# A change to a kernel

A Trainium2 kernel in raw Bass. Each change is traced through the code before it is run; then its result is given, and at the end why.

## The inputs

From the reference program:

~~~python
kernel_name = 'mk_prb_d1_jaxref_r4_d96c4e'
~~~

The reference program's inputs, by name, type and shape:

~~~text
L0_attn_x: float32 [8, 512, 256]
L0_attn_Wg: float32 [256, 256]
L0_attn_bg: float32 [256]
L0_attn_Wv: float32 [256, 256]
L0_attn_bv: float32 [256]
L0_attn_Wd: float32 [256, 256]
L0_attn_bd: float32 [256]
L0_ffn_Wg: float32 [8, 256]
L0_ffn_bg: float32 [8]
L0_ffn_bias: float32 [8]
L0_ffn_W1: float32 [8, 1024, 256]
L0_ffn_b1: float32 [8, 1024]
L0_ffn_W2: float32 [8, 256, 1024]
L0_ffn_b2: float32 [8, 256]
L0_ffn_Ws1: float32 [1024, 256]
L0_ffn_bs1: float32 [1024]
L0_ffn_Ws2: float32 [256, 1024]
L0_ffn_bs2: float32 [256]
~~~

## The kernel

This version passes the check below. Parts that the changes do not touch are left out, as marked.

~~~python
from contextlib import ExitStack, contextmanager
import concourse.bass as bass
from concourse import mybir
F32, F16, I32, U32 = mybir.dt.float32, mybir.dt.float16, mybir.dt.int32, mybir.dt.uint32
ALU, ACT, AX = mybir.AluOpType, mybir.ActivationFunctionType, mybir.AxisListType
RMAX, RADD = bass.bass_isa.ReduceOp.max, bass.bass_isa.ReduceOp.add
P = 128
SEQS, SEQ, D, H, E = 8, 512, 256, 1024, 8
TOKENS = SEQS * SEQ
TPB = SEQ // P
KD, KH = D // P, H // P
ROWS, MID, LOW = 256, 128, 64
# ... lines 13 to 18 left out
NW = E + 1
HALF = KD * H
WSET = 4 * HALF
GATES = 3 * D
GCOL = GATES + E
XSCALE = 256.0
TOP = 2.0 ** 14
EXPONENT = 0x7F800000
SMALLEST = float(48 << 23)
EPS = 1e-5
SATURATED = 17.5
RING = 4
AHEAD = 3
PROJ = 6
WIDE = 2
WARM = 24
EVENTS = PROJ + KH
EV_A, H_A, S_A = SEQS * EVENTS, SEQS * KH, 2 * SEQS
# ... lines 37 to 43 stand in the diff
TAIL = SLOTS - FIXED
class Slot:
    def __init__(self, n, c, rows, kth, unit, got, added):
        self.n, self.c, self.rows, self.kth, self.unit = n, c % DEEP, rows, kth, unit
# ... lines 48 to 60 left out
class Tally:
    def __init__(self, eng, sem):
        self.eng, self.sem, self.base, self.k = eng, sem, 0, 0
    def mark(self, ins):
        ins.then_inc(self.sem, 1)
        self.k += 1
    def settle(self):
        self.eng.wait_ge(self.sem, self.base + self.k)
# ... lines 69 to 77 left out
def layer(nc, x, w1, w2, gates, b1, b2, gbias, sbias, out):
    ctx = ExitStack()
    with ctx:
        def sb(name, shape, dt):
            return ctx.enter_context(nc.sbuf_tensor(name, shape, dt))
        def sem(name):
            return ctx.enter_context(nc.semaphore(name))
        xhl_dram = nc.dram_tensor("xhl_rows", (TOKENS + ROWS, 2 * D), F16, kind="Internal").ap()
        list_dram = nc.dram_tensor("lists", (LIST, 2), U32, kind="Internal").ap()
        W = sb("W", [P, NW * WSET], F16)
        PT = sb("PT", [P, NW, NPAR], F32)
# ... lines 89 to 92 left out
        arena = sb("arena", [P, 7680], F32)
# ... lines 94 to 98 left out
        before = sb("before", [P, P], F16)
# ... lines 100 to 108 left out
        xT = [r[:, :].rearrange("p (q n) -> p q n", q=4) for r in rows]
# ... lines 110 to 118 left out
        xt = [arena[:, 2048 + i * 1024:3072 + i * 1024] for i in range(2)]
# ... lines 120 to 123 left out
        graw = arena[:, 4096:4096 + KD * GCOL]
# ... lines 125 to 133 left out
        gw_flat = W[:, last:last + 2 * KD * GCOL].rearrange("p (s n) -> p s n", s=2)
        gw = W[:, last:last + 2 * KD * GCOL].rearrange("p (s c n) -> p s c n", s=2, c=KD)
        at = last + 2 * KD * GCOL
        xhl = W[:, at:at + 4 * SEQ].rearrange("p (t n) -> p t n", t=TPB)
        xs = W[:, at + 4 * SEQ:at + 8 * SEQ].bitcast(F32)
# ... lines 139 to 142 left out
        stats = small[:, 0:24].rearrange("p (t n) -> p t n", t=TPB)
        mv = small[:, 24:32].rearrange("p (t n) -> p t n", t=TPB)
        ve, rs, neghalf, half = small[:, 32:36], small[:, 36:40], small[:, 40:44], small[:, 44:46]
        ssq, total, bound, root = small[:, 234:238], small[:, 48:50], small[:, 50:51], small[:, 52:54]
        pw, scl = small[:, 56:59], small[:, 64:66]
        a_gate, a_half = small[:, 72:73], small[:, 73:74]
        b1max, b1red = small[:, 80:89], small[:, 90:99]
        gb, gb2 = small[:, 100:108], small[:, 108:116]
# ... lines 151 to 155 left out
        item_at, item_at_i = rt[:, 488:488 + TAIL], rt[:, 504:504 + TAIL].bitcast(I32)
# ... lines 157 to 160 left out
        scratch = small[:, 172:173]
# ... lines 162 to 168 left out
        shift = rt[:, 524:528]
# ... lines 170 to 187 left out
        ps_t = bank[6]
        ps_t16 = ps_t[:, :].bitcast(F16)
        ps_low16 = ps_e[3][:, :].bitcast(F16)
        ps_l = bank[7]
# ... lines 192 to 198 stand in the diff
        stage_used = [[sem(f"stage_used{l}{part}") for part in range(2)] for l in range(2)]
        gw_ok = sem("gw_ok")
        ssq_ok, norm_ok, scale_ok, whi_ok = sem("ssq_ok"), sem("norm_ok"), sem("scale_ok"), sem("whi_ok")
        var_ok, rs_ok, xs_ok, xhi_ok, xhl_ok = (sem(n) for n in ("var_ok", "rs_ok", "xs_ok", "xhi_ok", "xhl_ok"))
        b1_ok, b1_red, iota_ok, bias_half = sem("b1_ok"), sem("b1_red"), sem("iota_ok"), sem("bias_half")
        xhl_out = sem("xhl_out")
        xT_ps, xT_ok = sem("xT_ps"), sem("xT_ok")
        logit_ps, top_ok, tanh_ok, mask_ok, rank_ps = (
            sem(n) for n in ("logit_ps", "top_ok", "tanh_ok", "mask_ok", "rank_ps"))
        place_ok, entry_ok = sem("place_ok"), sem("entry_ok")
        list_out = [sem(f"list_out{i}") for i in range(2)]
        ev_ps, ev_act = sem("ev_ps"), sem("ev_act")
        hhl_ok, y_ps, y_ok = sem("hhl_ok"), sem("y_ps"), sem("y_ok")
        dec_ok = sem("dec_ok")
        scan_ok, scanT_ps, r_ok = sem("scan_ok"), sem("scanT_ps"), sem("r_ok")
        o_out = sem("o_out")
        route_ok = sem("route_ok")
        rows_list_in = [sem(f"rows_list_in{i}") for i in range(DEEP)]
        adds_list_in = [sem(f"adds_list_in{i}") for i in range(DEEP)]
        b2_in = [sem(f"b2_in{i}") for i in range(DEEP)]
        rows_in = [sem(f"rows_in{i}") for i in range(DEEP)]
        low_w1_in, low_w2_in, mid_w1_in = (sem(n) for n in ("low_w1_in", "low_w2_in", "mid_w1_in"))
        yT_ok, yT_ps, add_ok = sem("yT_ok"), sem("yT_ps"), sem("add_ok")
        rowsT_ps, rowsT_ok = sem("rowsT_ps"), sem("rowsT_ok")
        par_in = [sem(f"par_in{i}") for i in range(DEEP)]
        add_out = [sem(f"add_out{i}") for i in range(2)]
        dve_own, pool_own = sem("dve_own"), sem("pool_own")
        block = ctx.enter_context(nc.Block())
        x_v = x.rearrange("(b t p) d -> b p t d", t=TPB, p=P)
        xhl_v = xhl_dram[0:TOKENS].rearrange("(b t p) d -> b p t d", t=TPB, p=P)
        out_v = out[0:TOKENS].rearrange("(b t p) d -> b p t d", t=TPB, p=P)
        w1_v = w1.rearrange("e (c p) h -> e p c h", p=P)
        w2_v = w2.rearrange("e (j p) d -> e p j d", p=P)
        def chunks(ap, n):
            return ap.rearrange("p (t n) -> p t n", t=n)
        @block.sync
        def _(sp):
            def load_x(b):
                sp.dma_start(chunks(xt[b % 2], TPB), x_v[b]).then_inc(x_in[b % 2], 16)
            def load_w(layer_, part, n):
                c = (KD, KH)[layer_] // 2
# ... lines 240 to 251 stand in the diff
            sp.dma_start(bs2[:, :], b2[0].partition_broadcast(P)).then_inc(bs2_in, 16)
            load_x(1)
            for l in range(2):
                for part in range(2):
# ... lines 256 to 258 left out
            sp.dma_start(list_v[0:P], spare).then_inc(spare_out, 16)
            sp.dma_start(list_v[P:LIST // ROWS], spare[0:LIST // ROWS - P]).then_inc(spare_out, 16)
            sp.dma_start(xhl_dram[TOKENS:].rearrange("(p t) d -> p (t d)", t=2),
                         zeros.bitcast(F16)).then_inc(spare_out, 16)
            sp.dma_start(out[TOKENS:].rearrange("(p t) d -> p (t d)", t=2), zeros).then_inc(spare_out, 16)
            def store_xhl(b):
                sp.wait_ge(xhl_ok, b + 1)
                sp.dma_start(xhl_v[b], xhl).then_inc(xhl_out, 16)
            def store_base(b):
                sp.wait_ge(y_ok, 2 * b + 2 + 2)
                sp.dma_start(out_v[b], chunks(acc, TPB)).then_inc(o_out, 16)
            def next_weights(n, l, part):
                sp.wait_ge(stage_used[l][part], n if n > 2 else 1)
                load_w(l, part, n)
            store_xhl(0)
            for b in range(SEQS):
# ... lines 275 to 286 left out
                if b == SEQS - 1:
                    sp.wait_ge(route_ok, 1)
                    first_at = sp.value_load(slot_at[0:1, 0:1], min_val=0, max_val=LIST - ROWS)
                    for u in range(2):
                        sp.wait_ge(list_out[u], SEQS // 2 * 2 * TPB * 16)
                    sp.wait_ge(spare_out, 64)
                    def set_of(s):
                        return sp.value_load(slot_set[0:1, bass.ds(s.column, 1)], min_val=0, max_val=NW - 1)
                    def load_list(s, to, landed, a=None):
                        if a is None:
                            a = sp.value_load(slot_at[0:1, bass.ds(s.column, 1)], min_val=0, max_val=LIST - s.rows)
                        sp.dma_start(to[s.c][0:s.parts, 0:s.tiles, :], list_dram[bass.ds(a, s.rows), :].rearrange(
                            "(p t) c -> p t c", t=s.tiles)).then_inc(landed[s.c], 16)
                    def set_values(s):
                        w = set_of(s)
                        sp.dma_start(par[s.c][:, :].unsqueeze(1), PT[:, bass.ds(w, 1), :]).then_inc(par_in[s.c], 16)
                        sp.dma_start(b2rows[s.c][:, :].unsqueeze(1), b2[bass.ds(w, 1), :].partition_broadcast(
                            P)).then_inc(b2_in[s.c], 16)
                    for n in range(DEEP):
                        load_list(order(n), slot_rows, rows_list_in, None if n else first_at)
# ... lines 307 to 313 stand in the diff
                sp.wait_ge(rows_in[s.c], s.got)
                load_list(s4, slot_rows, rows_list_in)
            def values_of(s, s2):
                if s.n < 2:
# ... lines 318 to 325 left out
            def low_weights(s, l, used):
                if s.kth == 0:
                    for part in range(2):
                        sp.wait_ge(stage_used[l][part], NW)
# ... lines 330 to 367 left out
        def _(pool):
            own = Tally(pool, pool_own)
            def made(ins):
# ... lines 371 to 384 left out
            def rstd(b):
                pool.wait_ge(var_ok, b + 1)
                made(pool.tensor_tensor(out=rs, in0=ve, in1=neghalf, op=ALU.pow))
                own.settle()
                pool.tensor_tensor(out=shift, in0=shift, in1=rs, op=ALU.mult).then_inc(rs_ok, 1)
            def fill_entries(b):
                u = b % 2
                if b >= 2:
                    pool.wait_ge(list_out[u], b // 2 * 2 * TPB * 16)
                for k in range(2):
                    v = entry[u][:, :].rearrange("p (k t c) -> p k t c", k=2, c=2)[:, k, :, 0]
                    pool.tensor_copy(v, token[:, b * TPB:(b + 1) * TPB]).then_inc(entry_ok, 1)
# ... lines 397 to 419 left out
            pool.nop().then_inc(iota_ok, 1)
            fill_entries(0)
            pool.wait_ge(b1_ok, 1)
            pool.partition_all_reduce(b1red, b1max, P, RMAX).then_inc(b1_red, 1)
            pool.wait_ge(spare_out, 64)
# ... lines 425 to 451 left out
            def scatter_add(s):
                if s.n:
                    pool.wait_ge(add_out[1 - s.u], order(s.n - 1).added)
                for t in range(s.tiles):
# ... lines 456 to 459 left out
                    pool.indirect_dma_start(
                        out, bass.IndirectOffsetOnAxis(ap=slot_adds[s.c][0:s.parts, t, 0:1], axis=0),
                        y_sb[s.u][0:s.parts, t * D:(t + 1) * D], None, compute_op=ALU.add).then_inc(add_out[s.u], 16)
# ... lines 463 to 473 left out
        def _(act):
            A = nc.scalar.activation
            def squares(n, l, part):
                if isinstance(n, int) and n < 2:
                    act.wait_ge((w_in, early_in)[n][l][part], 16)
                else:
                    act.wait_ge(w_in[l][part], n * 16)
                if (l, part) == (0, 0):
                    act.wait_ge(norm_ok, n + 1)
                o = n * WSET + l * 2 * HALF + part * HALF // 2
                if isinstance(n, int) and n == NW - 1:
                    o = (at + 4 * SEQ if l == 0 else n * WSET) + part * HALF // 2
                ins = A(W[:, bass.ds(o, HALF // 2)], landing(n, l)[:, part * HALF // 2:(part + 1) * HALF // 2],
                        ACT.Square, accum_out=ssq[:, 2 * l + part:2 * l + part + 1])
                if (l, part) == (1, 1):
                    ins.then_inc(ssq_ok, 1)
            def high_part(n, l, part):
                if (l, part) == (0, 0):
                    act.wait_ge(scale_ok, n + 2)
                    A(scratch_a, half[:, 0:1], ACT.Copy)
                o = n * WSET + l * 2 * HALF + part * HALF // 2
                ins = A(W[:, bass.ds(o, HALF // 2)], landing(n, l)[:, part * HALF // 2:(part + 1) * HALF // 2],
                        ACT.Copy, scale=scl[:, l:l + 1])
                ins.then_inc(whi_ok, 1)
            def x_high(b):
                act.wait_ge(xs_ok, b + 1)
                A(xhl[:, :, 0:D], chunks(xs, TPB), ACT.Copy).then_inc(xhi_ok, 1)
            def x_T(b, u, i):
                act.wait_ge(xT_ps, b * 2 + i + 1)
                turned = ps_low16 if isinstance(b, int) and (b, i) == (0, 1) else ps_t16
                A(xT[u][:, 2 * i:2 * i + 2, :], chunks(turned, 2), ACT.Copy).then_inc(xT_ok, 1)
            def score(b):
                act.wait_ge(top_ok, b + 1)
                A(top_t, small[:, 200:208], ACT.Tanh, scale=0.5).then_inc(tanh_ok, 1)
            def projection(b, u, i):
# ... lines 509 to 514 left out
                A((sg[ch], tv[ch], dec)[g], ps_e[(2 * u + i) % RING][:, :], ACT.Tanh,
                  bias=sbt[:, 2 * g + ch:2 * g + ch + 1], scale=(a_half, a_gate, a_half)[g]).then_inc(ev_act, 1)
            def gelu_wide(b, u, i):
                act.wait_ge(ev_ps, b * EVENTS + PROJ + i + 1)
                act.wait_ge(hhl_ok, b * KH + i + 1 + RING - WIDE)
                A(h32w[i % WIDE], ps_e[(2 * u + PROJ + i) % RING][:, :], ACT.Gelu, bias=PT[:, 0, 4 + i:5 + i],
                  scale=PT[:, 0, 0:1]).then_inc(ev_act, 1)
            def gelu(s, i, first=False):
                act.wait_ge(ev_ps, s.unit + i + EV_A + 1)
                act.wait_ge(hhl_ok, H_A + RING if first and i < RING else s.unit + i + H_A + 1)
                k, p, e = i % RING, par[s.c], KH // s.units
                r = s.rows if e > 1 else ROWS
                for jj in range(e):
                    c = slice(jj * r, (jj + 1) * r)
                    ins = A(h32[k][:, c], ps_e[k][:, c], ACT.Gelu, bias=p[:, 4 + e * i + jj:5 + e * i + jj],
                            scale=p[:, 0:1])
                ins.then_inc(ev_act, 1)
            def rows_T(s):
                act.wait_ge(rowsT_ps, s.n + 1)
                A(xgT_flat[s.u][:, 0:4 * s.rows], ps_t16[:, 0:4 * s.rows], ACT.Copy).then_inc(rowsT_ok, 1)
            def decay(b, ch):
                act.wait_ge(ev_act, RING + b * EVENTS + 3 * ch + 3)
                A(dec, dec, ACT.Identity, bias=half[:, 0:1], scale=0.499).then_inc(dec_ok, 1)
            def normed(b, u):
                act.wait_ge(rs_ok, b + 1)
                act.wait_ge(xhl_ok, b)
                for t in range(TPB):
                    ins = A(xs[:, t * D:(t + 1) * D], xt[u][:, t * D:(t + 1) * D], ACT.Identity, bias=shift[:, t:t + 1],
                            scale=rs[:, t:t + 1])
                ins.then_inc(xs_ok, 1)
            def opening():
                for i in range(2):
                    projection(0, 0, i)
                for part in range(2):
                    high_part(0, 0, part)
                projection(0, 0, 2)
                decay(0, 0)
# ... lines 552 to 572 stand in the diff
                high_part(1, 0, 0)
                gelu_wide(0, 0, 6)
                high_part(1, 0, 1)
                gelu_wide(0, 0, 7)
                high_part(1, 1, 0)
                x_T(1, 1, 0)
                high_part(1, 1, 1)
                x_T(1, 1, 1)
            def sequence(b, u, last_=False):
                for i in range(PROJ):
# ... lines 583 to 585 left out
                    if i == 1:
                        if last_:
                            score(b)
                        squares(b + 1, 0, 0)
                    if i == 4:
                        if not last_:
                            score(b)
                        squares(b + 1, 0, 1)
                if last_:
                    act.wait_ge(xhl_out, 16 * SEQS)
                for i in range(KH):
                    gelu_wide(b, u, i)
                    if i in ((1, 2) if last_ else (0, 1)):
                        squares(b + 1, 1, i - last_)
                    if i == 1 and not last_:
                        normed(b + 1, 1 - u)
                    if i == 2 and not last_:
                        act.wait_ge(xhl_out, b * 16 + 16)
                        x_high(b + 1)
                    if 0 <= i - 3 < 4:
                        high_part(b + 1, (i - 3) // 2, (i - 3) % 2)
                if last_:
                    rows_T(order(0))
                else:
                    for i in range(2):
# ... lines 611 to 627 stand in the diff
            opening()
            with act.Fori(0, SEQS // 2 - 1) as it:
                for v in range(2):
                    sequence(it * 2 + 1 + v, (1 + v) % 2)
            sequence(SEQS - 1, 1, last_=True)
            def slot(s, turn1=None, turn2=None, first=False):
                act.wait_ge(par_in[s.c], (s.n - s.c) * 4 + 16)
                for j in range(KH):
                    gelu(s, j, first)
# ... lines 637 to 654 left out
        def _(dve):
            own = Tally(dve, dve_own)
            V = nc.vector
            def seq(ins):
                own.mark(ins)
                own.settle()
            def scales(n):
                dve.wait_ge(norm_ok, 1 if n is None else n + 2)
                sums = ps_y[0][:, 0:4] if n is None or isinstance(n, int) and n == 0 else ps_l[:, 128:132]
                if isinstance(n, int) and n == 0:
                    dve.wait_ge(b1_red, 1)
                root_i, pw_i, scl_i = root.bitcast(I32), pw[:, 2:3].bitcast(I32), scl.bitcast(I32)
# ... lines 667 to 677 stand in the diff
                own.mark(V.tensor_scalar(set_[:, 0:1], root[:, 0:1], 2.0 ** 63 / (TOP * XSCALE), None, ALU.mult))
                seq(V.tensor_scalar(pw_i, bound.bitcast(I32), EXPONENT, None, ALU.bitwise_and))
                own.mark(V.tensor_scalar(set_[:, 1:2].bitcast(I32), pw_i, -1.0, float(268 << 23), ALU.mult, ALU.add))
# ... lines 681 to 687 stand in the diff
                ins = V.scalar_tensor_tensor(out=W[:, bass.ds(o + HALF, HALF // 2)],
                                             in0=landing(n, l)[:, part * HALF // 2:(part + 1) * HALF // 2],
                                             scalar=scl[:, l:l + 1], in1=W[:, bass.ds(o, HALF // 2)], op0=ALU.mult,
                                             op1=ALU.subtract)
                ins.then_inc(stage_used[l][part], 1)
            def variances(b, u):
                dve.wait_ge(x_in[u], (b - u) * 8 + 16)
                for t in range(TPB):
                    own.mark(V.bn_stats(stats[:, t, :], xt[u][:, t * D:(t + 1) * D]))
                own.settle()
                V.memset(scratch, 0.0)
                for t in range(TPB):
                    own.mark(V.bn_aggr(mv[:, t, :], stats[:, t, :]))
                own.settle()
# ... lines 702 to 707 stand in the diff
                                ALU.subtract).then_inc(xhl_ok, 1)
            def scan_input(b, ch):
                dve.wait_ge(ev_act, b * EVENTS + 3 * ch + 2 + RING)
                own.mark(V.scalar_tensor_tensor(out=sg[ch], in0=sg[ch], scalar=1.0, in1=tv[ch], op0=ALU.add,
                                                op1=ALU.mult))
            def scan(b, ch):
                own.settle()
                dve.wait_ge(dec_ok, b * 2 + ch + 1)
                V.tensor_tensor_scan(tv[ch], dec, sg[ch], 0.0, ALU.mult, ALU.add).then_inc(scan_ok, 1)
            def residual(b, u, i):
                dve.wait_ge(scanT_ps, b * 2 + i + 1 + 2)
                c = slice(i * 512, (i + 1) * 512)
                V.scalar_tensor_tensor(out=acc[:, c], in0=ps_t[:, :], scalar=0.5, in1=xt[u][:, c], op0=ALU.mult,
                                       op1=ALU.add).then_inc(r_ok, 1)
            def shared_result(b, i):
                dve.wait_ge(y_ps, (b + 1) * KH + RING)
                c = slice(i * 512, (i + 1) * 512)
                V.scalar_tensor_tensor(out=acc[:, c], in0=ps_y[i][:, :], scalar=PT[:, 0, 2:3], in1=acc[:, c],
                                       op0=ALU.mult, op1=ALU.add).then_inc(y_ok, 1)
            def best_two(b, part):
                if part == 0:
                    dve.wait_ge(logit_ps, b + 1)
                    both_parts = ps_l[:, 0:64].rearrange("p (t s e) -> p t s e", s=2, e=E)
                    seq(V.scalar_tensor_tensor(out=z, in0=both_parts[:, :, 1, :],
                                               scalar=a_gate, in1=gb.unsqueeze(1).to_broadcast([P, TPB, E]),
                                               op0=ALU.mult, op1=ALU.add))
                    seq(V.scalar_tensor_tensor(out=z, in0=both_parts[:, :, 0, :], scalar=a_gate, in1=z,
                                               op0=ALU.mult, op1=ALU.add))
                    seq(V.tensor_scalar(z, z, SATURATED, None, ALU.min))
                elif part in (1, 3):
                    k, src = part // 2, (z, z2)[part // 2]
                    seq(V.tensor_reduce(top_z[:, k, :], src, AX.X, ALU.max))
                    seq(V.tensor_tensor(eq, src, top_z[:, k, :].unsqueeze(2).to_broadcast([P, TPB, E]),
                                        ALU.is_equal))
                    seq(V.tensor_tensor(key, eq, desc, ALU.mult))
                else:
                    k = part // 2 - 1
                    seq(V.tensor_reduce(best, key, AX.X, ALU.max))
                    seq(V.tensor_tensor(oh[:, k], key, best.unsqueeze(2).to_broadcast([P, TPB, E]), ALU.is_equal))
                    if k == 0:
                        seq(V.scalar_tensor_tensor(out=z2, in0=oh[:, 0], scalar=-1e30, in1=z, op0=ALU.mult,
                                                   op1=ALU.add))
                    else:
                        V.tensor_tensor(mask.rearrange("p (t e) -> p t e", e=E), oh[:, 0], oh[:, 1],
                                        ALU.add).then_inc(top_ok, 1)
            def places(b, u):
                dve.wait_ge(rank_ps, b + 1)
                ranks = ps_l[:, 64:96].rearrange("p (t e) -> p t e", e=E)
                seq(V.tensor_tensor(pos, ranks, carry.unsqueeze(1).to_broadcast([P, TPB, E]), ALU.add))
                own.mark(V.tensor_tensor(carry, carry, ps_l[:, 96:104], ALU.add))
                seq(V.tensor_tensor(ohp, oh, pos.unsqueeze(1).to_broadcast([P, 2, TPB, E]), ALU.mult))
                seq(V.tensor_reduce(place_f, ohp, AX.X, ALU.add))
                dve.wait_ge(entry_ok, b * 2 + 2)
                own.mark(V.tensor_copy(place[u][:, :], place_f))
                dve.wait_ge(tanh_ok, b + 1)
                v = entry[u][:, :].bitcast(F32).rearrange("p (n c) -> p n c", c=2)[:, :, 1:2]
                V.tensor_scalar(v, top_t.unsqueeze(2), 0.5, 0.5, ALU.mult, ALU.add).then_inc(place_ok, 1)
            def split(v, hi, lo, p):
                seq(V.tensor_scalar(hi, v, p[:, 1:2], None, ALU.mult))
                V.scalar_tensor_tensor(out=lo, in0=v, scalar=p[:, 1:2], in1=hi, op0=ALU.mult,
                                       op1=ALU.subtract).then_inc(hhl_ok, 1)
            def split_wide(b, i):
                dve.wait_ge(ev_act, b * EVENTS + PROJ + i + 1 + RING)
                dve.wait_ge(y_ps, b * KH + i + 1 + RING - WIDE)
                split(h32w[i % WIDE], hhlw[i % WIDE][:, 0, :], hhlw[i % WIDE][:, 1, :], PT[:, 0, :])
            def split_h(s, i, first=False):
                dve.wait_ge(ev_act, s.unit + i + EV_A + 1 + RING)
                dve.wait_ge(y_ps, H_A + RING if first and i < RING else s.unit + i + H_A + 1)
# ... lines 776 to 810 stand in the diff
                        best_two(b, part)
                for part in range(2):
                    low_part(b, 1, part)
                    if last_ and part == 0:
                        places(b, u)
                if not last_:
                    shared_result(b - 1, 0)
                    shared_result(b - 1, 1)
                    for part in range(5):
                        best_two(b, part)
                scan_input(b, 0)
                scan(b, 0)
                if last_:
                    shared_result(b - 1, 0)
                    shared_result(b - 1, 1)
                scan_input(b, 1)
                if not last_:
# ... lines 828 to 873 left out
            def late_tables(part):
# ... lines 875 to 935 left out
                else:
                    seq(V.tensor_tensor(sets[:, tail], sets[:, tail], item_sets, ALU.add))
                    own.mark(V.tensor_scalar(slot_set[:, tail], sets[:, tail], float(E - 1), 1.0, ALU.min, ALU.add))
                    own.settle()
# ... lines 940 to 943 left out
            for e in range(E):
                own.mark(V.memset(desc[:, :, e], float(E - e)))
                own.mark(V.memset(ebase[:, e:e + 1], float(e * TOKENS)))
                own.mark(V.memset(carry[:, e:e + 1], float(e * TOKENS)))
            own.mark(V.memset(one, 1.0))
            own.mark(V.memset(scratch, 0.0))
# ... lines 950 to 970 stand in the diff
                for v in range(2):
                    sequence(it * 2 + 2 + v, v)
            sequence(SEQS - 2, 0)
            sequence(SEQS - 1, 1, last_=True)
            shared_result(SEQS - 1, 0)
            shared_result(SEQS - 1, 1)
            def turn(s):
                dve.wait_ge(y_ps, s.unit + s.units + H_A + RING)
                V.tensor_scalar(yT, ps_y[s.u][:, 0:KD * LOW], par[s.c][:, 2:3], None, ALU.mult).then_inc(yT_ok, 1)
# ... lines 980 to 1042 left out
        def _(pe):
            T = nc.tensor
            PASSES = ((0, 0), (0, 1), (1, 0))
            def x_transposes(b, i, to=ps_t16):
                for q in range(2):
                    for t in range(TPB):
                        c = (2 * i + q) * P
                        ins = T.transpose(to[:, q * SEQ + t * P:q * SEQ + (t + 1) * P], xhl[:, t, c:c + P],
                                          ident[:, :])
                ins.then_inc(xT_ps, 1)
            def norm_sum(n, sums):
                pe.wait_ge(ssq_ok, n + 2)
                T.matmul(sums, onesf[:, :], ssq, start=True, stop=True).then_inc(norm_ok, 1)
            def logits(b, u, first):
                pe.wait_ge(xT_ok, b * 2 + 2)
                if not first:
                    pe.wait_ge(place_ok, b)
                for t in range(TPB):
                    for n in range(2 * KD):
                        c, xp = n // 2, n % 2
                        ins = T.matmul(ps_l[:, 2 * t * E:(2 * t + 2 - xp) * E], xT[u][:, 2 * xp + c, t * P:(t + 1) * P],
                                       gw[:, 0:2 - xp, c, GATES:GCOL], start=n == 0, stop=n == 2 * KD - 1,
                                       skip_group_check=True)
                ins.then_inc(logit_ps, 1)
            def ranks(b):
                pe.wait_ge(top_ok, b + 1)
                for v in range(TPB + 1):
                    n = min(TPB + 1 - v, TPB) * E
                    ins = T.matmul(ps_l[:, 64 + v * E:64 + v * E + n], (ones if v else before)[:, :],
                                   mask[:, 0:n], start=v == 0, stop=v == TPB, skip_group_check=True)
                ins.then_inc(rank_ps, 1)
            def scan_transposes(b, i):
                for t in range(2 * i, 2 * i + 2):
                    for ch in range(KD):
                        o = (t % 2) * D + ch * P
                        ins = T.transpose(ps_t[:, o:o + P], tv[ch][:, t * P:(t + 1) * P], identf[:, :])
                ins.then_inc(scanT_ps, 1)
            def projection(b, u, i):
                ch, g = divmod(i, 3)
                pe.wait_ge(ev_act, b * EVENTS + i + 1)
                for n in range(3 * KD):
                    c, (xp, wp) = n // 3, PASSES[n % 3]
                    o = g * D + ch * P
                    ins = T.matmul(ps_e[(2 * u + i) % RING][:, :], gw[:, wp, c, o:o + P], xT[u][:, 2 * xp + c, :],
                                   start=n == 0, stop=n == 3 * KD - 1)
                ins.then_inc(ev_ps, 1)
            def weights(w, o, n):
                return W[:, o:o + n] if w is None else W[:, bass.ds(w + o, n)]
            def layer1(ev, bank_, rhs, j, w):
                pe.wait_ge(ev_act, ev + 1)
                for n in range(3 * KD):
                    c, (wp, xp) = n // 3, PASSES[n % 3]
                    ins = T.matmul(bank_, weights(w, wp * HALF + c * H + j * P, P), rhs[:, 2 * xp + c, :],
                                   start=n == 0, stop=n == 3 * KD - 1)
                ins.then_inc(ev_ps, 1)
            def layer2(h, banks, j, w):
                for t in range(2 * len(banks)):
                    for hp, wp in PASSES:
                        ins = T.matmul(banks[t // 2][:, (t % 2) * D:(t % 2 + 1) * D], h[:, hp, t * P:(t + 1) * P],
# ... lines 1102 to 1104 left out
                ins.then_inc(y_ps, 1)
            def make(b, u, k):
                if k < PROJ:
                    projection(b, u, k)
                else:
                    layer1(b * EVENTS + k, ps_e[(2 * u + k) % RING][:, :], xT[u], k - PROJ, None)
            def first_layer(s, i, w):
# ... lines 1112 to 1116 left out
                from_, landed = (low_w1, low_w1_in) if s.rows == LOW else (mid_w1, mid_w1_in)
                if i == 0:
                    pe.wait_ge(landed, s.kth * 16 + 16)
                pe.wait_ge(ev_act, s.unit + i + EV_A + 1)
                for jj in range(2):
                    for n in range(3 * KD):
                        c, (wp, xp) = n // 3, PASSES[n % 3]
                        o = wp * HALF + c * H + (2 * i + jj) * P
                        ins = T.matmul(ps_e[i][:, jj * s.rows:(jj + 1) * s.rows], from_[:, o:o + P], rhs[:, 2 * xp + c, :],
                                       start=n == 0, stop=n == 3 * KD - 1)
                ins.then_inc(ev_ps, 1)
            def second_layer(s, j, w):
# ... lines 1129 to 1136 left out
                for c in range(KD if s.rows == LOW else 1):
                    for jj in range(2):
                        for hp, wp in PASSES:
# ... lines 1140 to 1145 left out
                            ins = T.matmul(to, left, right, start=(j, c, jj, hp, wp) == (0, 0, 0, 0, 0),
                                           stop=(j, jj, hp, wp) == (s.units - 1, 1, 1, 0), skip_group_check=True)
                ins.then_inc(y_ps, 1)
            def turn_back(s):
                pe.wait_ge(yT_ok, s.kth + 1)
                for c in range(KD):
                    ins = T.transpose(ps_l[0:LOW, c * P:(c + 1) * P], yT[:, c * LOW:(c + 1) * LOW], identf[:, :])
                ins.then_inc(yT_ps, 1)
            def row_transposes(s):
# ... lines 1155 to 1157 left out
                for q in range(4):
                    for t in range(s.tiles):
                        o = (q * s.tiles + t) * r
                        ins = T.transpose(ps_t16[:, o:o + r], xg[s.c][0:r, t, q * P:(q + 1) * P], ident[0:r, 0:r])
                ins.then_inc(rowsT_ps, 1)
            def weight_set(s):
# ... lines 1164 to 1178 stand in the diff
                        make(b, u, PROJ + i + AHEAD)
                    if i == KH - 1 and last_:
                        pe.wait_ge(route_ok, 1)
                        w = weight_set(order(0))
                        pe.wait_ge(r_ok, b * 2 + 2)
# ... lines 1184 to 1208 stand in the diff
                    for part in range(2):
                        pe.wait_ge(stage_used[0][part], NW)
                    pe.wait_ge(rowsT_ok, 1)
                    for j in range(AHEAD):
                        first_layer(order(0), j, w)
                    for part in range(2):
                        pe.wait_ge(stage_used[1][part], NW)
# ... lines 1216 to 1220 left out
                T.matmul(ps_e[2][:, 0:P], ones[:, :], ones[:, :], start=True, stop=True)
            pe.wait_ge(xhi_ok, 1)
            x_transposes(0, 0)
            pe.wait_ge(xhl_ok, 1)
# ... lines 1225 to 1231 stand in the diff
                    sequence(it * 2 + 1 + v, (1 + v) % 2)
            sequence(SEQS - 1, 1, last_=True)
            def slot(s, nxt, w, turn1=None, turn2=None, back=None):
                w_next = None
                for j in range(s.units):
                    i = j + AHEAD
# ... lines 1238 to 1265 left out
def kernel(**inputs):
# ... lines 1267 to 1270 left out
    b1 = np.concatenate([a["ffn_bs1"][None], a["ffn_b1"]])
# ... lines 1272 to 1288 left out
~~~

## The check

Each version is built for the chip and then run in the instruction-level simulator with its race detector on. The run must end, and the outputs must be finite and agree with the reference within bounds. A version can fail by a data race, a semaphore race, a deadlock, NaN or inf, wrong values, a read of memory that it has not written, or a refusal by the build. The simulator fills memory that was never written with NaN and refuses most reads of bytes that still belong to an earlier tile.

## Change 1, to the kernel above

~~~diff
--- before.py
+++ after.py
@@ -37,7 +37,7 @@
 UNITS = {ROWS: KH, MID: KH // 2, LOW: KH // 2}
 COLUMN = {ROWS: 0, MID: NA, LOW: NA + NB}
 assert [SIZES.count(r) for r in (ROWS, MID, LOW)] == [NA, NB, NC]
-PER = 46
+PER = 45
 NPAR = 12
 SPREAD = {None: (10, 11, 13, 14, 16, 18, 20), SEQS - 2: (9, 10, 11, 12, 13, 14, 15), SEQS - 1: (3, 4, 5, 5, 6, 7, 8)}
 FIXED = NA - 1
@@ -192,7 +192,9 @@
         x_in = [sem(f"x_in{i}") for i in range(2)]
         w_in = [[sem(f"w_in{l}{part}") for part in range(2)] for l in range(2)]
         early_in = [[sem(f"early_in{l}{part}") for part in range(2)] for l in range(2)]
-        gate_in, tab_in, bs2_in = sem("gate_in"), sem("tab_in"), sem("bs2_in")
+        gate_in = [sem(f"gate_in{c}") for c in range(KD)]
+        b1_in, tab_in, bs2_in = sem("b1_in"), sem("tab_in"), sem("bs2_in")
+        x_half_in, xhi_half, ghi_half, set_ok = (sem(n) for n in ("x_half_in", "xhi_half", "ghi_half", "set_ok"))
         const_ok = sem("const_ok")
         spare_ok = sem("spare_ok")
         spare_out = sem("spare_out")
@@ -240,12 +242,14 @@
                 sp.dma_start(chunks(landing(n, layer_)[:, part * HALF // 2:(part + 1) * HALF // 2], c),
                              (w1_v, w2_v)[layer_][n][:, part * c:(part + 1) * c, :]).then_inc(
                                  (early_in if n == 1 else w_in)[layer_][part], 16)
-            load_x(0)
-            sp.dma_start(chunks(graw, KD), gates.rearrange("(c p) n -> p c n", p=P)).then_inc(gate_in, 16)
+            for i, landed in enumerate((x_half_in, x_in[0])):
+                sp.dma_start(chunks(xt[0], TPB)[:, 2 * i:2 * i + 2, :], x_v[0][:, 2 * i:2 * i + 2, :]).then_inc(landed, 16)
+            for c in range(KD):
+                sp.dma_start(graw[:, c * GCOL:(c + 1) * GCOL], gates[c * P:(c + 1) * P, :]).then_inc(gate_in[c], 16)
+            sp.dma_start(PT[:, :, 4:NPAR], b1).then_inc(b1_in, 16)
             for l in range(2):
                 for part in range(2):
                     load_w(l, part, 0)
-            sp.dma_start(PT[:, :, 4:NPAR], b1).then_inc(tab_in, 16)
             sp.dma_start(gb, gbias[0].partition_broadcast(P)).then_inc(tab_in, 16)
             sp.dma_start(gb2, gbias[1].partition_broadcast(P)).then_inc(tab_in, 16)
             sp.dma_start(sbt, sbias).then_inc(tab_in, 16)
@@ -307,7 +311,7 @@
                     for n in range(2):
                         load_list(order(n), slot_adds, adds_list_in)
                         if n == 0:
-                            sp.wait_ge(scale_ok, NW + 1)
+                            sp.wait_ge(set_ok, NW)
                         set_values(order(n))
                     store_base(b)
             def rows_list(s, s4):
@@ -552,21 +556,22 @@
                 projection(0, 0, 3)
                 projection(0, 0, 4)
                 high_part(0, 1, 0)
+                act.wait_ge(spare_out, 64)
+                act.wait_ge(set_ok, 1)
+                gelu_wide(0, 0, 0)
                 projection(0, 0, 5)
                 high_part(0, 1, 1)
-                act.wait_ge(spare_out, 64)
-                gelu_wide(0, 0, 0)
+                gelu_wide(0, 0, 1)
                 decay(0, 1)
                 score(0)
                 squares(1, 0, 0)
-                gelu_wide(0, 0, 1)
+                gelu_wide(0, 0, 2)
                 squares(1, 0, 1)
-                gelu_wide(0, 0, 2)
-                normed(1, 1)
                 gelu_wide(0, 0, 3)
                 squares(1, 1, 0)
+                squares(1, 1, 1)
                 gelu_wide(0, 0, 4)
-                squares(1, 1, 1)
+                normed(1, 1)
                 act.wait_ge(xhl_out, 16)
                 x_high(1)
                 gelu_wide(0, 0, 5)
@@ -611,17 +616,24 @@
                         x_T(b + 1, 1 - u, i)
             nc.scalar.preload_act_table(ACT.Gelu)
             act.nop().then_inc(ev_act, RING)
-            act.wait_ge(gate_in, 16)
-            for part in range(2):
-                c = slice(part * GCOL, (part + 1) * GCOL)
-                A(gw_flat[:, 0, c], graw[:, c], ACT.Square, accum_out=ssq[:, part:part + 1])
-            A(ssq[:, 2:4], graw[:, 0:2], ACT.Square).then_inc(ssq_ok, 1)
-            normed(0, 0)
-            x_high(0)
+            for t in range(TPB):
+                if t < KD:
+                    c = slice(t * GCOL, (t + 1) * GCOL)
+                    act.wait_ge(gate_in[t], 16)
+                    A(gw_flat[:, 0, c], graw[:, c], ACT.Square, accum_out=ssq[:, t:t + 1])
+                if t == KD - 1:
+                    A(ssq[:, 2:4], graw[:, 0:2], ACT.Square).then_inc(ssq_ok, 1)
+                if t == 0:
+                    act.wait_ge(rs_ok, 1)
+                ins = A(xhl[:, t, 0:D], xt[0][:, t * D:(t + 1) * D], ACT.Identity, bias=shift[:, t:t + 1],
+                        scale=rs[:, t:t + 1])
+                if t == 1:
+                    ins.then_inc(xhi_half, 1)
+            ins.then_inc(xhi_ok, 1)
             act.wait_ge(scale_ok, 1)
-            A(gw_flat[:, 0, :], graw, ACT.Copy, scale=scl[:, 0:1]).then_inc(whi_ok, 1)
-            for i in range(2):
-                x_T(0, 0, i)
+            A(gw[:, 0, :, 0:D], chunks(graw, KD)[:, :, 0:D], ACT.Copy, scale=scl[:, 0:1]).then_inc(ghi_half, 1)
+            x_T(0, 0, 0)
+            A(gw[:, 0, :, D:GCOL], chunks(graw, KD)[:, :, D:GCOL], ACT.Copy, scale=scl[:, 0:1]).then_inc(whi_ok, 1)
             for part in range(4):
                 squares(0, part // 2, part % 2)
             act.wait_ge(bias_half, 1)
@@ -667,11 +679,11 @@
                 seq(V.tensor_reduce(total, sums.rearrange("p (l q) -> p l q", q=2), AX.X, ALU.add))
                 seq(V.tensor_scalar(total.bitcast(I32), total.bitcast(I32), SMALLEST, 0.5, ALU.max, ALU.mult))
                 seq(V.tensor_scalar(root_i, total.bitcast(I32), EXPONENT, None, ALU.bitwise_and))
-                own.mark(V.tensor_scalar(scl_i[:, 0:2], root_i, -1.0, float((268 - 63) << 23), ALU.mult, ALU.add))
+                V.tensor_scalar(scl_i[:, 0:2], root_i, -1.0, float((268 - 63) << 23), ALU.mult,
+                                ALU.add).then_inc(scale_ok, 1)
                 if n is None:
                     own.mark(V.tensor_scalar(a_gate, root[:, 0:1], 2.0 ** 63 / (TOP * XSCALE), None, ALU.mult))
-                    V.tensor_scalar(a_half, root[:, 0:1], 2.0 ** 62 / (TOP * XSCALE), None,
-                                    ALU.mult).then_inc(scale_ok, 1)
+                    own.mark(V.tensor_scalar(a_half, root[:, 0:1], 2.0 ** 62 / (TOP * XSCALE), None, ALU.mult))
                     return
                 set_ = PT[:, bass.ds(n, 1), :].squeeze(1)
                 seq(V.tensor_scalar(bound, root[:, 0:1], 2.0 ** 68, b1red[:, bass.ds(n, 1)], ALU.mult, ALU.add))
@@ -681,7 +693,7 @@
                 if isinstance(n, int) and n == NW - 1:
                     own.settle()
                 V.tensor_scalar(set_[:, 2:3], root[:, 1:2], 2.0 ** 63 / TOP ** 2, pw[:, 2:3], ALU.mult,
-                                ALU.mult).then_inc(scale_ok, 1)
+                                ALU.mult).then_inc(set_ok, 1)
             def low_part(n, l, part):
                 dve.wait_ge(whi_ok, n * 4 + 2 + 2 * l + part)
                 o = n * WSET + l * 2 * HALF + part * HALF // 2
@@ -702,6 +714,35 @@
                 own.mark(V.tensor_scalar(shift.unsqueeze(2), mv[:, :, 0:1], -1.0, None, ALU.mult))
                 V.tensor_scalar(ve.unsqueeze(2), mv[:, :, 1:2], EPS, XSCALE ** -2, ALU.add,
                                 ALU.mult).then_inc(var_ok, 1)
+            def first_x():
+                for i, landed in enumerate((x_half_in, x_in[0])):
+                    dve.wait_ge(landed, 16)
+                    for t in range(2 * i, 2 * i + 2):
+                        own.mark(V.bn_stats(stats[:, t, :], xt[0][:, t * D:(t + 1) * D]))
+                own.settle()
+                V.memset(scratch, 0.0)
+                for t in range(TPB):
+                    own.mark(V.bn_aggr(mv[:, t, :], stats[:, t, :]))
+                own.settle()
+                own.mark(V.tensor_scalar(shift.unsqueeze(2), mv[:, :, 0:1], -1.0, None, ALU.mult))
+                V.tensor_scalar(ve.unsqueeze(2), mv[:, :, 1:2], EPS, XSCALE ** -2, ALU.add,
+                                ALU.mult).then_inc(var_ok, 1)
+                dve.wait_ge(b1_in, 16)
+                V.tensor_reduce(b1max, PT[:, :, 4:NPAR], AX.X, ALU.max, apply_absolute_value=True).then_inc(b1_ok, 1)
+                dve.wait_ge(rs_ok, 1)
+                for t in range(TPB):
+                    own.mark(V.tensor_scalar(xs[:, t * D:(t + 1) * D], xt[0][:, t * D:(t + 1) * D], rs[:, t:t + 1],
+                                             shift[:, t:t + 1], ALU.mult, ALU.add))
+            def first_low():
+                for i, made in enumerate((xhi_half, xhi_ok)):
+                    t = slice(2 * i, 2 * i + 2)
+                    dve.wait_ge(made, 1)
+                    ins = V.tensor_tensor(xhl[:, t, D:2 * D], chunks(xs, TPB)[:, t, :], xhl[:, t, 0:D], ALU.subtract)
+                ins.then_inc(xhl_ok, 1)
+            def gate_low(cols, made):
+                dve.wait_ge(made, 1)
+                V.scalar_tensor_tensor(out=gw[:, 1, :, cols], in0=chunks(graw, KD)[:, :, cols], scalar=scl[:, 0:1],
+                                       in1=gw[:, 0, :, cols], op0=ALU.mult, op1=ALU.subtract).then_inc(gw_ok, 1)
             def x_low(b):
                 dve.wait_ge(xhi_ok, b + 1)
                 V.tensor_tensor(xhl[:, :, D:2 * D], chunks(xs, TPB), xhl[:, :, 0:D],
@@ -776,35 +817,39 @@
                 k, c = i % RING, slice(0, s.rows * KH // s.units)
                 split(h32[k][:, c], hhl[k][:, 0, c], hhl[k][:, 1, c], par[s.c])
             def opening():
-                for part in range(5):
+                for part in range(4):
                     best_two(0, part)
                 scales(0)
-                variances(1, 1)
+                scan_input(0, 0)
                 for part in range(2):
                     low_part(0, 0, part)
-                scan_input(0, 0)
                 scan(0, 0)
-                for part in range(2):
-                    low_part(0, 1, part)
+                best_two(0, 4)
+                low_part(0, 1, 0)
+                split_wide(0, 0)
+                low_part(0, 1, 1)
+                split_wide(0, 1)
                 scan_input(0, 1)
-                split_wide(0, 0)
                 scan(0, 1)
-                split_wide(0, 1)
-                places(0, 0)
                 split_wide(0, 2)
+                variances(1, 1)
+                split_wide(0, 3)
                 dve.wait_ge(bs2_in, 16)
                 own.mark(V.tensor_scalar(bs2[:, :], bs2[:, :], 0.5, None, ALU.mult))
                 residual(0, 0, 0)
-                split_wide(0, 3)
+                places(0, 0)
+                split_wide(0, 4)
                 residual(0, 0, 1)
                 scales(1)
-                split_wide(0, 4)
                 split_wide(0, 5)
                 x_low(1)
-                low_part(1, 0, 0)
                 split_wide(0, 6)
-                low_part(1, 0, 1)
                 split_wide(0, 7)
+                dve.wait_ge(iota_ok, 1)
+                own.mark(V.tensor_copy(starts, starts_i))
+                own.mark(V.tensor_copy(item_at, item_at_i))
+                for part in range(2):
+                    low_part(1, 0, part)
             def sequence(b, u, last_=False):
                 if last_:
                     for part in range(5):
@@ -950,21 +995,19 @@
             own.mark(V.memset(b1max, 0.0))
             own.mark(V.memset(PT[:, :, 3:4], 0.0))
             own.settle()
-            variances(0, 0)
+            first_x()
             scales(None)
-            x_low(0)
-            dve.wait_ge(whi_ok, 1)
-            V.scalar_tensor_tensor(out=gw_flat[:, 1, :], in0=graw, scalar=scl[:, 0:1], in1=gw_flat[:, 0, :],
-                                   op0=ALU.mult, op1=ALU.subtract).then_inc(gw_ok, 1)
-            dve.wait_ge(tab_in, 64)
-            V.tensor_reduce(b1max, PT[:, :, 4:NPAR], AX.X, ALU.max, apply_absolute_value=True).then_inc(b1_ok, 1)
-            seq(V.tensor_tensor(gb, gb, gb2, ALU.add))
+            first_low()
+            gate_low(slice(0, D), ghi_half)
+            dve.wait_ge(xT_ps, 2)
+            V.tensor_copy(xT[0][:, 2:4, :], chunks(ps_low16, 2)).then_inc(xT_ok, 1)
+            gate_low(slice(D, GCOL), whi_ok)
+            dve.wait_ge(tab_in, 48)
+            own.mark(V.tensor_tensor(gb, gb, gb2, ALU.add))
             own.mark(V.tensor_scalar(sbt[:, 0:2], sbt[:, 0:2], 0.5, None, ALU.mult))
             own.mark(V.tensor_scalar(sbt[:, 4:6], sbt[:, 4:6], 0.5, None, ALU.mult))
-            dve.wait_ge(iota_ok, 1)
-            seq(V.tensor_copy(starts, starts_i))
-            seq(V.tensor_copy(item_at, item_at_i))
             V.engine_nop().then_inc(bias_half, 1)
+            own.settle()
             opening()
             sequence(1, 1)
             with own.loop(SEQS // 2 - 2, 2 * PER) as it:
@@ -1164,15 +1207,20 @@
                 w = pe.value_load(slot_set[0:1, bass.ds(s.column, 1)], min_val=0, max_val=NW - 1)
                 return pe.snap(w * WSET)
             def sequence(b, u, first=False, last_=False):
+                if first:
+                    pe.wait_ge(xT_ok, 2)
+                    pe.wait_ge(gw_ok, 1)
+                    make(b, u, 0)
+                    pe.wait_ge(gw_ok, 2)
                 logits(b, u, first)
-                for k in range(PROJ + AHEAD):
+                for k in range(int(first), PROJ + AHEAD):
                     if k == PROJ and first:
                         for part in range(2):
                             pe.wait_ge(stage_used[0][part], 1)
                     make(b, u, k)
-                    if k == (2 if last_ else PROJ - 1):
+                    if k == (2 if last_ else PROJ + 1 if first else PROJ - 1):
                         ranks(b)
-                    if k == 1 and first:
+                    if k == 2 and first:
                         norm_sum(0, ps_y[0][:, 0:4])
                 for i in range(KH):
                     if i + AHEAD < KH:
@@ -1184,25 +1232,24 @@
                         row_transposes(order(0))
                     if i == 0:
                         pe.wait_ge(y_ok, b * 2 + 2)
-                        if first:
-                            for part in range(2):
-                                pe.wait_ge(stage_used[1][part], 1)
+                    if first and i % 4 == 0:
+                        pe.wait_ge(stage_used[1][i // 4], 1)
                     pe.wait_ge(hhl_ok, b * KH + i + 1 + RING)
                     layer2(hhlw[i % WIDE], ps_y, i, None)
-                    if i == (2 if first else last_):
+                    if i == (4 if first else last_):
                         pe.wait_ge(place_ok, b + 1)
                         norm_sum(b + 1, ps_l[:, 128:132])
-                    if i == 1:
+                    if i == 1 + first:
                         pe.wait_ge(scan_ok, b * 2 + 2)
                         scan_transposes(b, 0)
-                    if i == 2:
+                    if i == 2 + first:
                         pe.wait_ge(r_ok, b * 2 + 1)
                         scan_transposes(b, 1)
-                    if i == 4 + first and not last_:
+                    if i == 4 + 2 * first and not last_:
                         pe.wait_ge(xhl_ok, b + 2)
                         pe.wait_ge(r_ok, b * 2 + 2)
                         x_transposes(b + 1, 0)
-                    if i == 5 + first and not last_:
+                    if i == 5 + 2 * first and not last_:
                         pe.wait_ge(xT_ok, b * 2 + 3)
                         x_transposes(b + 1, 1)
                 if last_:
@@ -1225,7 +1272,6 @@
             x_transposes(0, 1, ps_low16)
             for i in range(WARM // 2):
                 T.matmul(ps_e[2][:, 0:P], ones[:, :], ones[:, :], start=True, stop=True)
-            pe.wait_ge(gw_ok, 1)
             sequence(0, 0, first=True)
             with pe.Fori(0, SEQS // 2 - 1) as it:
                 for v in range(2):
~~~

### Trace

1. Hunks in order.
- `PER` goes from 46 to 45.
- Semaphores: `gate_in` becomes a list; `b1_in`, `x_half_in`, `xhi_half`, `ghi_half` and `set_ok` are new.
- SP: the first x load is in halves, gates per chunk, b1 moved earlier. The `set_values` guard becomes `set_ok, NW`.
- ACT `opening`: `gelu_wide(0, 0, 0)` goes ahead of `projection(0, 0, 5)`; `normed(1, 1)` moves later.
- ACT preamble: `normed(0, 0)` and `x_high(0)` are replaced by direct writes into `xhl`; the gate copy is in two pieces; `x_T(0, 0, 1)` is removed.
- DVE: `scales` signals `scale_ok` at `scl` and `set_ok` at the end. `first_x`, `first_low` and `gate_low` are new, `opening` is reordered, and DVE copies `ps_low16` into `xT[0]`.
- PE: projection 0 precedes the logits, and `ranks`, `norm_sum` and the transposes move for `first`.

2. `PER`. Does the tally still agree? `scales(n)` loses one `own.mark`, on `scl_i`, which now increments `scale_ok`. Sequences call `scales` once each, so 46 - 1 = 45. The other edited DVE functions are outside the loop.

3. SP loads. `x_half_in` and `x_in[0]` each receive 16, and `first_x` waits for 16 on each before its two token groups. `gate_in[c]` gets 16, waited on by `act.wait_ge(gate_in[t], 16)`. `tab_in` now has gb, gb2 and sbt: 48, matching `dve.wait_ge(tab_in, 48)`. b1 has its own semaphore and is waited on before the reduce.

4. `scale_ok` and `set_ok`. `scales(None)` gives `scale_ok` 1 and `scales(n)` gives n + 2, as `high_part` waits. `set_ok` reaches 9 = NW after n = 0..8. `scl` is read by DVE in `gate_low` after `ghi_half`, which ACT raises after waiting `scale_ok` 1. `a_half` is now written after that signal. ACT first uses it in `projection(0, 0, 0)`, after `act.wait_ge(bias_half, 1)`, which comes from a later DVE `engine_nop`. The Trainium skill's Vector engine page says such a nop reaches the engine, and the PSUM page calls the VectorE queue strict FIFO. Many `seq` settles also lie between for `a_half`. The two `sbt` writes are the only ones directly in front of the nop, so for those the claim rests on FIFO order alone.

5. `xT_ok` with two producers. ACT adds 1 in `x_T(0, 0, 0)`, DVE adds 1 in its copy. PE waits for 2, which needs both, and no wait for 1 exists. The DVE copy reads `ps_e[3]` as f16 from PSUM into two 512-column planes, after `xT_ps` 2. PE writes bank `ps_e[3]` again only in projection 3, past `xT_ok` 2. This closes.

6. `gw_ok`. Projection 0 uses g = 0, columns 0:128, inside `slice(0, D)`, after `gw_ok` 1. The logits use `GATES:GCOL`, after `gw_ok` 2.

7. The reordered ACT events. ACT issues projections 0 to 4, then gelu 0, then projection 5. Do the ring guards still mean what they meant? PE guards each bank by count: `pe.wait_ge(ev_act, b * EVENTS + i + 1)` in `projection` and `pe.wait_ge(ev_act, ev + 1)` in `layer1`. `ev_act` starts at RING = 4. With u = 0, event k sits in `ps_e[k % 4]`.
- k = 4 (bank 0) waits for 5: one ACT event, projection 0, reader of bank 0. Right.
- k = 8 (bank 0) waits for 9: five events, projections 0 to 4. Projection 4 read bank 0. Right.
- k = 9 (bank 1) waits for 10: six events. In the new order the sixth is gelu 0, reader of bank 6 % 4 = 2. Bank 1 holds projection 5, whose reader is the seventh event.

8. Does something else order PE's k = 9 after ACT's projection 5? k = 9 is `make(b, u, PROJ + i + AHEAD)` at i = 0, right after the k = 8 iteration; the printed loop has only `if i + AHEAD < KH:` before it. PE's earlier waits inside `sequence(0, 0, first=True)`, besides those on `ev_act`, are `xT_ok`, `gw_ok`, `ssq_ok` 2 in `norm_sum(0)`, `stage_used[0][part]` 1 and `top_ok` 1 in `ranks`. `stage_used[0]` comes from `low_part(0, 0, part)`, which needs `high_part(0, 0, part)`, issued before projection 2. `top_ok` comes from `best_two(0, 4)` after `scan(0, 0)`, needing `dec_ok` 1 from `decay(0, 0)`, before projection 3. None involves projection 5. The wait for `hhl_ok` stands after this `make`.
   So once gelu 0 completes, `ev_act` is 10, PE may start `layer1(9)` with `start=n == 0` into `ps_e[1]`, and ACT starts the Tanh that reads `ps_e[1]`. Nothing orders them. The hidden lines of ACT's `projection` can only delay ACT, which cannot hold PE back. The PSUM page says two engines on one bank and quadrant at once raise a collision, and here the bytes are also the same.

9. Is the wait of gelu 0 itself reachable? It needs `ev_ps` 7, from PE's k = 6, which needs `ev_act` 7: three events. It also needs `set_ok` 1 from `scales(0)`, which needs `norm_sum(0)` at k = 2 and `b1_red`. So the run does reach the conflict. `split_wide(0, 0)` waits for `ev_act` 11, satisfied only past projection 5; later events are back in order.

10. `xs_ok` after the removal of `normed(0, 0)`. Its only printed increment is `ins.then_inc(xs_ok, 1)` in `normed`. `first_x` writes `xs` with `own.mark` only, and the new ACT loop raises `xhi_half` and `xhi_ok`. Thus `normed(1, 1)` brings `xs_ok` to 1, while `x_high(1)` does `act.wait_ge(xs_ok, b + 1)`, that is 2. The next `normed` is later on the same ACT stream. On the printed lines ACT then stops for ever, in `opening` after gelu 4.

11. Remaining places. `xs` is settled by the `seq` calls in `scales(None)` before `first_low` reads it, and `xhl` halves are guarded by `xhi_half` and `xhi_ok`. The moved `starts` and `item_at` copies keep their `iota_ok` wait; their readers lie in left-out lines.

12. Weighing. Two faults stand: the unordered reuse of `ps_e[1]` around projection 5, and the missing `xs_ok` increment. Projection 5 and `layer1(9)` run well before `x_high(1)`, and the missing order exists on every schedule. The race detector should therefore speak first, with the hang behind it. Forecast: a data race on PSUM bank `ps_e[1]` between PE and ACT.

Verdict before the run: it fails with a data race (chance of passing: 3 in 100).

### Result

The version failed with a data race.

~~~text
RaceCondition: Single-core race (core 0)
READ(arena) without proper synchronization with prior op WRITE(arena) which is Activation instruction #26, but this READ is only synchronized with Activation instructions through #25.
Prior Instruction I-3860 : ACT Activation wait:S[scan_ok]>=1 out=[dt.float32@arena_set+7168:[[7680, 128], [1, 512]]] in=[dt.float32@bank1_set:[[512, 128], [1, 512]], dt.float32@small_set+121:[[256, 128], [1, 1]], dt.float32@small_set+73:[[256, 128], [1, 1]], 0] func=ActivationFunctionType.Tanh  update:S[ev_act]++1
Current Instruction I-3866 : ACT Activation wait:S[ev_act]>=10 out=[dt.float32@arena_set+7168:[[7680, 128], [1, 512]]] in=[dt.float32@arena_set+7168:[[7680, 128], [1, 512]], dt.float32@small_set+44:[[256, 128], [1, 1]], 0.499, 0] func=ActivationFunctionType.Identity  update:S[dec_ok]++1
~~~

## Trying a fix

Step 7 found the swapped events: `ev_act>=10` is reached by gelu 0, before projection 5. The message's reader I-3866 is `decay(0, 1)`; its input comes from projection 5, I-3860, #26, and its wait covers #25. The patch restores that order and supplies step 10's missing `xs_ok` count.

~~~diff
--- before.py
+++ after.py
@@ -557,8 +557,8 @@
                 projection(0, 0, 4)
                 high_part(0, 1, 0)
+                projection(0, 0, 5)
                 act.wait_ge(spare_out, 64)
                 act.wait_ge(set_ok, 1)
                 gelu_wide(0, 0, 0)
-                projection(0, 0, 5)
                 high_part(0, 1, 1)
                 gelu_wide(0, 0, 1)
@@ -617,4 +617,5 @@
             nc.scalar.preload_act_table(ACT.Gelu)
             act.nop().then_inc(ev_act, RING)
+            act.nop().then_inc(xs_ok, 1)
             for t in range(TPB):
                 if t < KD:
~~~

Projection 5 again brings `ev_act` to 10 and gelu 0 brings it to 11, so `decay(0, 1)` and the PE's reuse of `ps_e[1]` both wait for the right event. The first `xs_ok` count replaces that of the removed `normed(0, 0)`; `x_high(1)` then passes at 2, after `normed(1, 1)`. Projection 5 waits for `scan_ok` 1, which needs no later ACT event. The remaining risk is a buffer overlap in left-out lines that the reordered opening exposes. Chance of passing: 71 in 100.

The patched version passed the check.

The patched version passed, in the simulator only, not on a chip. The run confirms both edits together; neither was run alone, so it does not prove that the `xs_ok` count was needed, though the printed counts require it. The patch cures the fault and adds no order beyond the old one. It gives up one part of the change, gelu 0 ahead of projection 5; gelu 0 still precedes `high_part(0, 1, 1)`. The check reported no further fault.

## Why change 1 failed

The rule is that a wait on a count covers the increments that made the count, and not an instruction that the same engine issues after them. It comes from the code and the message. Before the change all six projections raised `ev_act` ahead of any gelu, so each wait numbered by event met its own event.

Chip, not run: between the two named instructions `high_part(0, 1, 1)` and `gelu_wide(0, 0, 1)` lie on one FIFO, and whether `dec` lands in time there is not settled. The same swap also lets `layer1` write `ps_e[1]` while projection 5 reads it; the Trainium skill's PSUM page says that such an overlap raises a collision and mostly returns wrong data. Harm follows if the write starts before the read has ended, which the printed code does not settle.

The trace in hindsight. Step 7 decided it, and it holds. The trace followed the count to the PE's write of `ps_e[1]`, a real gap by the printed waits but not the reported pair. Step 9 looked at `split_wide(0, 0)` and missed `decay(0, 1)`.

Step 12, "a data race on PSUM bank `ps_e[1]` between PE and ACT": the reported race is on `arena`, between two ACT instructions.

Step 4, "Many `seq` settles also lie between for `a_half`": none do. After its mark `scales(None)` returns, and no `seq` or settle is printed before `engine_nop`. So that step is also wrong that only the two `sbt` writes rest on FIFO order alone: `a_half` does too.

Step 10 holds by the printed lines, but the failing run stopped before it. In the patched version the count from the `nop` and the one from `normed(1, 1)` make the 2 for which `x_high(1)` waits.

To carry over. When instructions on one engine that raise the same counting semaphore are reordered, recompute for every wait on that count which instruction supplies the last increment, including waits by the same engine on its own results.
